# A change to a kernel

A Trainium2 kernel in raw Bass. Each change is traced through the code before it is run; then its result is given, and at the end why.

## The inputs

From the reference program:

~~~python
kernel_name = 'mk_gnn_ffn_d1_gnn_r8_481e9d'
~~~

The reference program's inputs, by name, type and shape:

~~~text
x: float32 [12500, 256]
src: int32 [200000]
dst: int32 [200000]
edge_weight: float32 [200000]
L0_gnn_W1: float32 [256, 256]
L0_gnn_b1: float32 [256]
L0_gnn_W2: float32 [256, 256]
L0_gnn_b2: float32 [256]
L0_ffn_W1: float32 [256, 1024]
L0_ffn_b1: float32 [1024]
L0_ffn_Wg: float32 [1024, 8]
L0_ffn_bg: float32 [8]
L0_ffn_Wd: float32 [8, 1024, 256]
L0_ffn_bd: float32 [8, 256]
~~~

## The kernel

This version passes the check below. Parts that the changes do not touch are left out, as marked.

~~~python
import concourse.bass as bass
from concourse import mybir
from contextlib import ExitStack
P = 128
def bass_gnn_then_routed_ffn(
    nc: bass.Bass,
    x: bass.AP,
    src: bass.AP,
    dst: bass.AP,
    edge_weight: bass.AP,
    gnn_W1: bass.AP,
    gnn_b1: bass.AP,
# ... lines 13 to 16 left out
    ffn_Wg: bass.AP,
    ffn_bg: bass.AP,
    ffn_Wd: bass.AP,
# ... lines 20 to 26 stand in the diff
    HID = ffn_W1.shape[1]
    NX = ffn_Wg.shape[1]
    KC = C // P
    KH = HID // P
    T = 4
    GE = T * P
    W = 96
    SLOTS = 8
    HALF = SLOTS // 2
    ITERS = -(-E // (GE * SLOTS))
    NG = ITERS * SLOTS
    NH = NG // HALF
    NB = -(-N // P)
    LAST = N - (NB - 1) * P
    NPAD = NB * P
    LEAD = 2
    DEPTH = 5
    AGG = NPAD + W
    GCH = -(-NG // P)
    TBL = NG + 8
    FULL_ROWS = E // GE
    LAST_EDGES = E - FULL_ROWS * GE
    BODY = (GCH - 1) * P
    TAILG = NG - BODY
    NT = NB + NX - 1
    QB = 4
    RING = 2 * QB
    LB = 7
    PAY = HID + C
    FAR = float(NT * P)
    PG = P + NX
    PERB = 512 // PG
    FUSED = 2 * PERB
# ... lines 60 to 76 stand in the diff
            return ctx.enter_context(nc.sbuf_tensor(name, shape, dt))
        def ps(name, shape):
            return ctx.enter_context(nc.psum_tensor(name, shape, f32))
        def sem(name):
            return ctx.enter_context(nc.semaphore(name))
        aggT = sb("aggT", [P, KC, AGG])
# ... lines 83 to 89 stand in the diff
        cur = sb("cur", [P, T])
        woff = sb("woff", [P, KWIN + 1])
        regs = sb("regs", [1, NH, 4], i32)
        wins = sb("wins", [1, NG, 2], i32)
        wg1 = sb("wg1", [P, KC, C])
        wg2 = sb("wg2", [P, KC, C])
        w1 = sb("w1", [P, KC, HID])
        identg = sb("identg", [P, KH, PG])
        b1col = sb("b1col", [P, KH])
        brow = sb("brow", [P, 2 * C + NX])
        zb = sb("zb", [P, C])
        ident = sb("ident", [P, P])
# ... lines 102 to 108 stand in the diff
        rstd = sb("rstd", [P, LNB, T])
        nmr = sb("nmr", [P, LNB, T])
        zeros = sb("zeros", [P, KC, P])
# ... lines 112 to 115 left out
        HT = work[:, 0:HID].rearrange("p (k n) -> p k n", k=KH)
        hid = work[:, HID:2 * HID].rearrange("p (k n) -> p k n", k=KH)
        payh = work[:, 2 * HID:3 * HID]
        w0 = 3 * HID
        xnT = work[:, w0:w0 + C].rearrange("p (k n) -> p k n", k=KC)
        xn2, x1, xb = (work[:, w0 + C * n:w0 + C * (n + 1)] for n in (1, 2, 3))
        hout = payh[:, 0:C]
        bstat = sb("bstat", [P, 6])
        bmv = sb("bmv", [P, 2])
        bstd = sb("bstd", [P, 2])
        lgpart = sb("lgpart", [P, 2, NX])
# ... lines 127 to 138 stand in the diff
            v = flat[:, n * RW:(n + 1) * RW]
            return (v if dt is f32 else v.bitcast(dt)).rearrange("p (c e) -> p c e", c=GCH)
        rdst_i, rsrc_i, rwgt, rdst, rsrc, rrel = table(0, i32), table(1, i32), table(2), table(3), table(4), table(5)
        def gvec(n, dt=f32):
            v = flat[:, 6 * RW + n * GCH:6 * RW + (n + 1) * GCH]
            return v if dt is f32 else v.bitcast(dt)
        def grow(n, dt=f32):
            v = work[0:1, n * GCH * P:(n + 1) * GCH * P]
# ... lines 147 to 157 left out
        payx = flat[:, o2 + QB * C:o2 + QB * C + QB * PAY].rearrange("p (b f) -> p b f", b=QB)
# ... lines 159 to 166 left out
        pA = ps("pA", [P, 2, 512])
# ... lines 168 to 171 left out
        pOV = pZ[:, C:C + KC * W]
        pROW = (pC[0:1, 0:NG], pC[0:1, 512:512 + NG], pT[0:1, 0:NG])
        pL = pT[:, 0:2 * NT]
        pF = pC[:, :].rearrange("p (b n) -> p b n", b=2)[:, :, 0:PERB * PG].rearrange("p b (c g) -> p b c g", g=PG)
        pLG = pA[:, 1, KC * W:KC * W + NX]
        block = ctx.enter_context(nc.Block())
# ... lines 178 to 184 stand in the diff
        s_tchain = sem("dve_table_step")
        s_float = sem("edge_rows_float")
        s_tT = sem("table_transposed")
# ... lines 188 to 192 left out
        s_xin = [sem(f"x_loaded_{i}") for i in range(SLOTS)]
        s_xst = [sem(f"xn_stored_{i}") for i in range(SLOTS)]
# ... lines 195 to 199 left out
        s_na = sem("normalised_by_act")
        s_np = sem("normalised_by_pool")
        s_aggclear = sem("aggT_cleared")
# ... lines 203 to 208 stand in the diff
        s_ovS = [sem(f"overflow_S_ready_{l}") for l in range(2)]
        s_ovmm = [sem(f"overflow_multiplied_{l}") for l in range(2)]
        s_ovadd = [sem(f"overflow_added_{l}") for l in range(2)]
        s_ovc = [sem(f"overflow_window_moved_{l}") for l in range(2)]
        s_stage = [sem(f"block_staged_{l}") for l in range(2)]
        s_z = [sem(f"Z_ready_{l}") for l in range(2)]
        s_zexp = [sem(f"Z_exp_ready_{l}") for l in range(2)]
# ... lines 216 to 222 stand in the diff
        s_xb = sem("x_block_loaded")
        s_tick = sem("dve_tick_step")
# ... lines 225 to 233 left out
        s_lgp = sem("logits_parts_ready")
        s_lg = sem("logits_copied")
# ... lines 236 to 242 stand in the diff
        s_oh = sem("choice_ready")
        s_rank = sem("ranks_ready")
# ... lines 245 to 260 left out
        def need(eng, semaphore, value):
            if isinstance(value, int) and value < 1:
                return
            eng.wait_ge(semaphore, value)
        def hold(eng, semaphore, value):
            if isinstance(value, int) and value < 1:
                return
            eng.wait_ge(semaphore, value)
            if not isinstance(value, int):
                eng.sem_inc(s_held[eng.engine], 1)
        class Steps:
            def __init__(self, eng, semaphore):
                self.eng, self.sem, self.base, self.n = eng, semaphore, 0, 0
            def then(self, ins, own=False):
                self.n += 1
                ins.then_inc(self.sem, 1)
                (hold if own else need)(self.eng, self.sem, self.base + self.n)
# ... lines 278 to 285 left out
        def block_of(j):
            return bass.ds(j * -P + (NB - 1) * P, P)
        def flows(k, j):
            return not isinstance(j, int) or j - k < NB
        def half_flags(eng, h):
            v = eng.value_load(regs[0:1, bass.ds(h, 1), 0], min_val=0, max_val=(1 << 17) - 1)
            return v >> 16, (v >> 8) & 255, v & 255
        def overflow_windows(eng, g):
            ws = eng.value_load(wins[0:1, bass.ds(g, 1), 0], min_val=0, max_val=NG * P)
            we = eng.value_load(wins[0:1, bass.ds(g, 1), 1], min_val=0, max_val=NG * P)
            return ws, we
        def ticks(eng, start, end, tick):
            with eng.If(start < end):
# ... lines 299 to 304 stand in the diff
                return x[bass.ds(c * (T * P), T * P), :].rearrange("(t p) f -> p t f", p=P)
            def xn_chunk(c):
                return xn_d[bass.ds(c * (T * P), T * P), :].rearrange("(t p) f -> p t f", p=P)
            AHEAD = SLOTS - 2
            for c in range(2):
                sp.dma_start(rows[:, c, :, :], x_chunk(c)).then_inc(s_xin[c], 16)
            sp.wait_ge(s_rows_clear, 3)
            for to, frm in ((rdst_i, dst), (rsrc_i, src), (rwgt, edge_weight)):
                sp.dma_start(to[:, 0:GCH - 1, :],
                             frm[0:BODY * GE].rearrange("(c p e) -> p c e", p=P, e=GE)).then_inc(s_rows, 16)
                sp.dma_start(to[0:FULL_ROWS - BODY, GCH - 1, :],
                             frm[BODY * GE:FULL_ROWS * GE].rearrange("(p e) -> p e", e=GE)).then_inc(s_rows, 16)
                sp.dma_start(to[FULL_ROWS - BODY:FULL_ROWS - BODY + 1, GCH - 1, 0:LAST_EDGES],
                             frm[FULL_ROWS * GE:E].rearrange("(a e) -> a e", a=1)).then_inc(s_rows, 16)
            for c in range(2, AHEAD):
                sp.dma_start(rows[:, c, :, :], x_chunk(c)).then_inc(s_xin[c], 16)
            for i in runs(sp, LNI):
                for s in range(SLOTS):
                    c = SLOTS * i + s
                    to = (s + AHEAD) % SLOTS
                    if not isinstance(i, int) or c + AHEAD <= LNC:
                        need(sp, s_xst[to], 16 * (i + 1 if s >= 2 else i))
                        if isinstance(i, int) and c + AHEAD == LNC:
                            sp.dma_start(rows[:, to, 0, :], x[LNC * T * P:(NB - 1) * P, :]).then_inc(s_xin[to], 16)
                            sp.dma_start(rows[0:LAST, to, 1, :], x[(NB - 1) * P:N, :]).then_inc(s_xin[to], 16)
                        else:
                            sp.dma_start(rows[:, to, :, :], x_chunk(c + AHEAD)).then_inc(s_xin[to], 16)
# ... lines 332 to 334 left out
                    sp.dma_start(xn_chunk(c), rows[:, s, :, :]).then_inc(s_xst[s], 16)
            sp.wait_ge(s_nd, LNC + 1)
            sp.wait_ge(s_na, LNC + 1)
            sp.dma_start(xn_d[LNC * T * P:(NB - 1) * P, :], rows[:, 0, 0, :]).then_inc(s_xst[0], 16)
            sp.dma_start(xn_d[(NB - 1) * P:N, :], rows[0:LAST, 0, 1, :]).then_inc(s_xst[0], 16)
            for to, frm in ((wg1, gnn_W1), (wg2, gnn_W2), (w1, ffn_W1),
                            (identg[:, :, P:PG], ffn_Wg)):
                sp.dma_start(to[:, :, :], frm.rearrange("(k p) n -> p k n", p=P)).then_inc(s_w, 16)
            for at, frm in ((0, gnn_b1), (C, gnn_b2), (2 * C, ffn_bg)):
                n = frm.shape[0]
                sp.dma_start(brow[:, at:at + n], frm.rearrange("(a n) -> a n", a=1).to_broadcast([P, n]))\
# ... lines 346 to 388 stand in the diff
                             ffn_Wd[:, k * P:(k + 1) * P, :].rearrange("x p c -> p x c")).then_inc(s_wd, 16)
            sp.dma_start(bd, ffn_bd.rearrange("x (a c) -> a (x c)", a=1).to_broadcast([P, NX * C])).then_inc(s_wd, 16)
            sp.wait_ge(s_out[0], 16 * (NT // QB + 1))
            for q in range(1, QB):
                sp.wait_ge(s_out[q], 16 * (NT // QB))
        @block.gpsimd
        def _(pool):
            pool.memset(rdst_i[0:TAILG, GCH - 1, :], N - 1).then_inc(s_rows_clear, 1)
            pool.memset(rsrc_i[0:TAILG, GCH - 1, :], 0).then_inc(s_rows_clear, 1)
            pool.memset(rwgt[0:TAILG, GCH - 1, :], 0.0).then_inc(s_rows_clear, 1)
            pool.memset(ones[:, :], 1.0).then_inc(s_const, 1)
            pool.wait_ge(s_const, 1)
            pool.affine_select(out=ident[:, :], in_=ones[:, :], compare_op=ALU.is_equal, fill=0.0, base=0,
                               pattern=[[-1, P]], channel_multiplier=1).then_inc(s_const, 1)
            pool.affine_select(out=flip[:, :], in_=ones[:, :], compare_op=ALU.is_equal, fill=0.0, base=-(P - 1),
                               pattern=[[1, P]], channel_multiplier=1).then_inc(s_const, 1)
            pool.affine_select(out=before[:, :], in_=ones[:, :], compare_op=ALU.is_gt, fill=0.0, base=0,
# ... lines 406 to 414 stand in the diff
            for i in runs(pool, LNI):
                for s in range(SLOTS):
                    c = SLOTS * i + s
                    hold(pool, s_nmr, c + 1)
# ... lines 419 to 437 stand in the diff
                                .then_inc(s_gath[layer][s], 16)
            for i in runs(pool, NB // (2 * LB)):
                for n in range(2):
                    c = 2 * i + n
                    hold(pool, s_lmm, c - 1)
                    hold(pool, s_in, c + 1)
# ... lines 444 to 454 stand in the diff
                pool.indirect_dma_start(out, bass.IndirectOffsetOnAxis(ids[:, r:r + 1], 0), obuf[:, q, :],
                                        None, bounds_check=N - 1, oob_is_err=False).then_inc(s_out[q], 16)
            for q in range(QB):
                gather(q, q, q)
            for i in runs(pool, NT // RING):
# ... lines 460 to 466 left out
        def _(act):
            def copy_table(n):
# ... lines 469 to 471 left out
                at = NG - c * P - cnt
# ... lines 473 to 475 left out
            def root(c, par, n):
                act.wait_ge(s_var, c + 1)
                act.activation(std[:, par, 0:n], mv[:, par, 0:n, 1], ACT.Sqrt, bias=epsc[:, :]).then_inc(s_std, 1)
            def normalise(c, slot, par, n):
                act.wait_ge(s_nmr, c + 1)
                for t in range(1, max(n - 1, 2)):
                    last = act.activation(rows[:, slot, t, :], rows[:, slot, t, :], ACT.Identity,
                                          bias=nmr[:, par, t:t + 1], scale=rstd[:, par, t:t + 1])
                last.then_inc(s_na, 1)
            for i in runs(act, LNI):
# ... lines 486 to 491 stand in the diff
                        normalise(c - 1, (s - 1) % SLOTS, (s - 1) % LNB, T)
            root(LNC, 0, LTAIL)
            normalise(LNC - 1, SLOTS - 1, LNB - 1, T)
            normalise(LNC, 0, 0, LTAIL)
            act.wait_ge(s_tcopied, 3 * GCH)
            act.wait_ge(s_const, NCONST)
            act.wait_ge(s_grow, 1)
            act.activation(aggT[:, 1, :], zeros[:, 0, 0:1].to_broadcast([P, AGG]), ACT.Copy).then_inc(s_aggclear, 1)
# ... lines 500 to 505 left out
            def exponent(layer, j):
                act.wait_ge(s_zb[layer], j + 2)
                act.wait_ge(s_elu[layer], j + 1)
# ... lines 509 to 511 left out
            def tick1(j, h):
                if flows(0, j):
                    stage_block(0, j, h)
                exponent(0, j)
# ... lines 516 to 521 stand in the diff
                if flows(1, j):
                    exponent(1, j)
                if flows(2, j):
                    act.wait_ge(s_var2, j + 1)
# ... lines 526 to 532 stand in the diff
                if flows(4, j):
# ... lines 534 to 547 stand in the diff
                tick2(j, None)
            act.wait_ge(s_dlog, 1)
# ... lines 550 to 561 left out
        def _(dve):
# ... lines 563 to 565 left out
            dve.wait_ge(s_const, 3)
            v.tensor_copy(identg[:, :, 0:P], ident[:, :].unsqueeze(1).to_broadcast([P, KH, P])).then_inc(s_const, 1)
            def tables():
                dve.wait_ge(s_rows, 9 * 16)
                parts = ((P, slice(0, GCH - 1)), (TAILG, slice(GCH - 1, GCH)))
                for n, c in parts:
                    v.tensor_copy(rsrc[0:n, c, :], rsrc_i[0:n, c, :]).then_inc(s_float, 1)
                    tc.then(v.tensor_copy(rdst[0:n, c, :], rdst_i[0:n, c, :]))
                LO, HI, D, Q = gvec(0), gvec(1), gvec(2), gvec(3)
                Di, Qi, NVi = gvec(5, i32), gvec(6, i32), gvec(7, i32)
                tc.then(v.memset(flat[:, 6 * RW:6 * RW + 2 * GCH], 0.0))
# ... lines 577 to 582 stand in the diff
                     .then_inc(s_float, 1)
                assert W == 96
# ... lines 585 to 593 left out
            def statistics(c, slot, par, n):
                for t in range(n):
                    last = v.bn_stats(stats[:, par, t, :], rows[:, slot, t, :])
                lnc.then(last, own=True)
                for t in range(n):
                    last = v.bn_aggr(mv[:, par, t, :], stats[:, par, t, :])
                last.then_inc(s_var, 1)
            def scales(c, slot, par, n):
                dve.wait_ge(s_std, c + 1)
                lnc.then(v.reciprocal(rstd[:, par, 0:n], std[:, par, 0:n]))
                v.scalar_tensor_tensor(out=nmr[:, par, 0:n], in0=mv[:, par, 0:n, 0], scalar=-1.0,
                                       in1=rstd[:, par, 0:n], op0=ALU.mult, op1=ALU.mult).then_inc(s_nmr, 1)
# ... lines 606 to 621 left out
            dve.wait_ge(s_xin[0], 16 * (LNI + 2))
            dve.wait_ge(s_na, LNC - (LNB - 1))
            dve.wait_ge(s_np, LNC - (LNB - 1))
            statistics(LNC, 0, 0, LTAIL)
            scales(LNC - 1, SLOTS - 1, LNB - 1, T)
            scales(LNC, 0, 0, LTAIL)
            def stage_idx(layer, h, half):
                v.tensor_copy(idx[:, half, :, :], tsrc[:, :, bass.ds(h * HALF, HALF)].rearrange("p t g -> p g t"))\
                 .then_inc(s_idx[layer], 1)
            dve.wait_ge(s_tcopied, 3 * GCH)
# ... lines 632 to 637 stand in the diff
            tc.then(v.tensor_copy(LOr[:, 0:NG], pROW[0]))
            tc.then(v.tensor_copy(HIr[:, 0:NG], pROW[1]))
            tc.then(v.tensor_copy(NVf[:, 0:NG], pROW[2]))
            tc.then(v.tensor_tensor_scan(INC[:, 0:NG], NVf[:, 0:NG], NVf[:, 0:NG], 0.0, ALU.add, ALU.bypass))
            tc.then(v.tensor_tensor(STA[:, 0:NG], INC[:, 0:NG], NVf[:, 0:NG], ALU.subtract))
            for r, frm in ((0, STA), (1, INC)):
                tc.then(v.tensor_copy(wins[0:1, :, r], frm[:, 0:NG]))
            LO4 = LOr[:, 0:NG].rearrange("o (h g) -> o h g", g=HALF)
# ... lines 646 to 675 left out
            for sm in (s_zb[0], s_zb[1], s_xn2, s_hb, s_elu[0], s_elu[1], s_var2, s_xTc, s_lg):
                dve.sem_inc(sm, 1)
            dve.sem_inc(s_o, 2)
            dve.wait_ge(s_const, NCONST)
            dve.wait_ge(s_tcopied, 3 * GCH)
# ... lines 681 to 683 left out
            def build_S(layer, g, half):
                dve.wait_ge(s_mm[layer], g + (SLOTS - 1))
                for t in range(T):
                    last = v.tensor_scalar(S[:, half, t, :], iota_w[:, :], tdst[:, t, bass.ds(g, 1)],
                                           twgt[:, t, bass.ds(g, 1)], ALU.is_equal, ALU.mult)
                last.then_inc(s_S[layer], 1)
            def overflow(layer, g, base):
                ws, we = overflow_windows(dve, g)
                with dve.If(ws < we):
                    with dve.Fori(ws, we) as w:
                        k = within(w - ws + 1, 1, KWIN)
                        v.tensor_scalar(cur[:, :], tdst[:, :, bass.ds(g, 1)].rearrange("p t g -> p (t g)"),
                                        woff[:, bass.ds(k, 1)], None, ALU.subtract).then_inc(s_ovc[layer], 1)
                        dve.wait_ge(s_ovc[layer], w + 1)
                        for t in range(T):
                            last = v.tensor_scalar(Sov[:, t, :], iota_w[:, :], cur[:, t:t + 1],
                                                   twgt[:, t, bass.ds(g, 1)], ALU.is_equal, ALU.mult)
                        last.then_inc(s_ovS[layer], 1)
                        dve.wait_ge(s_ovmm[layer], w + 1)
                        at = within(base + k * W, 0, N - 1)
# ... lines 704 to 707 left out
            def edges_half(layer, h, with_overflow):
                for u in range(HALF):
                    g = HALF * h + u
                    if u % 2 == 0:
                        pair = dve.value_load(regs[0:1, bass.ds(h, 1), 1 + u // 2], min_val=0,
                                              max_val=(1 << 2 * PACK) - 1)
                        bases = [nc.s_assert_within(one, 0, N - 1, skip_runtime_bounds_check_because=
                                                    "a dst is below the number of nodes")
                                 for one in (pair & ((1 << PACK) - 1), pair >> PACK)]
                    hold(dve, s_add[layer], g + 2)
                    if with_overflow:
                        overflow(layer, g, bases[u % 2])
                    dve.wait_ge(s_mm[layer], g + 1 + SLOTS)
                    to = aggT[:, :, bass.ds(bases[u % 2], W)]
                    v.tensor_tensor(to, to, pA[:, u % 2, 0:KC * W].rearrange("p (k n) -> p k n", k=KC), ALU.add)\
                     .then_inc(s_add[layer], 1)
                    build_S(layer, g + 2, u % 2)
            def z_biased(layer, j):
                dve.wait_ge(s_z[layer], j + 1)
                dve.wait_ge(s_zexp[layer], j + 1)
                dve.wait_ge(s_elu[layer], j + 1)
                v.tensor_tensor(zb[:, :], pZ[:, 0:C], brow[:, layer * C:(layer + 1) * C], ALU.add)\
                 .then_inc(s_zb[layer], 1)
            def elu(layer, j, to):
# ... lines 732 to 738 stand in the diff
            def tick1(j):
                z_biased(0, j)
                elu(0, j, hout).then_inc(s_elu[0], 1)
                if flows(0, j):
                    dve.wait_ge(s_blkclear, j + 1)
            bc = Steps(dve, s_tick)
            def tick2(j):
                bc.base, bc.n = 3 * j, 0
# ... lines 747 to 757 left out
                if flows(1, j):
                    bc.then(elu(1, j, zb[:, :]))
                if flows(2, j):
                    dve.wait_ge(s_std2, j + 2)
                    bc.then(v.reciprocal(bstd[:, 1:2], bstd[:, 0:1]))
                    dve.wait_ge(s_xT, j + 1)
# ... lines 764 to 770 stand in the diff
                    bc.then(v.bn_stats(bstat[:, :], x1), own=True)
                    v.bn_aggr(bmv[:, :], bstat[:, :]).then_inc(s_var2, 1)
                dve.wait_ge(s_payc, j + 2)
                hold(dve, s_log, j + 2)
# ... lines 775 to 778 left out
                v.tensor_tensor(LG[:, bass.ds(j * -1 + (NB - 1 + DEPTH), 1), :].rearrange("p b e -> p (b e)"), lgpart[:, 0, :],
                                lgpart[:, 1, :], ALU.add).then_inc(s_lg, 1)
            for layer in range(2):
                if layer:
# ... lines 783 to 789 stand in the diff
                for half in range(2):
                    build_S(layer, half, half)
                with dve.Fori(0, ITERS) as i:
                    for half in range(2):
                        h = 2 * i + half
                        ovf, start, end = half_flags(dve, h)
                        with dve.If(ovf > 0):
# ... lines 797 to 806 left out
            dve.wait_ge(s_lg, NB + DEPTH + 1)
            dve.wait_ge(s_mm[1], NG + SLOTS)
            lg = LG[:, 0:NB, :]
            DL, EX, SC, OH, CNT, INC, PL = (gate(n) for n in range(7))
# ... lines 811 to 831 left out
            HB = NB // 2
# ... lines 833 to 835 left out
            for e in range(NX):
                last = v.tensor_tensor_scan(INC[:, :, e], CNT[:, :, e], CNT[:, :, e], 0.0, ALU.add, ALU.bypass)
            gc.then(last)
            gc.then(v.tensor_tensor(PL, INC, CNT, ALU.subtract))
            n_e, tiles, ends, starts, first = (zexp[:, 8 * n:8 * n + NX] for n in range(5))
# ... lines 841 to 850 left out
            for n in range(2):
                half = PL[:, n * HB:(n + 1) * HB, :]
# ... lines 853 to 888 left out
            def stage_ids(t, r):
                v.tensor_copy(ids[:, r:r + 1], lists[:, 0, bass.ds(t, 1)]).then_inc(s_ids, 1)
# ... lines 891 to 898 left out
            def output(t, q):
                ec = dve.value_load(etab[0:1, bass.ds(t, 1)], min_val=0, max_val=(NX - 1) * C)
                dve.wait_ge(s_y, t + 3)
                v.tensor_tensor(obuf[:, q, :], pA[:, q % 2, 0:C], bd[:, bass.ds(ec, C)], ALU.add).then_inc(s_yb, 1)
                dve.wait_ge(s_yb, t + 1)
                v.scalar_tensor_tensor(out=obuf[:, q, :], in0=obuf[:, q, :], scalar=lists[:, 1, bass.ds(t, 1)],
                                       in1=payx[:, q, HID:PAY], op0=ALU.mult, op1=ALU.add).then_inc(s_o, 1)
# ... lines 906 to 914 left out
            dve.wait_ge(s_out[0], 16 * (NT // QB))
            output(NT - 1, 0)
        @block.tensor
        def _(pe):
            mm = nc.tensor.matmul
            for layer in range(2):
                pe.sem_inc(s_mm[layer], SLOTS)
            pe.wait_ge(s_const, 3)
            pe.wait_ge(s_gvec, 1)
            for c in range(GCH):
                cnt = P if c < GCH - 1 else TAILG
                at = NG - c * P - cnt
                for to, vector in zip(pROW, (gvec(0), gvec(1), gvec(3))):
                    last = mm(to[:, at:at + cnt], vector[0:cnt, c:c + 1], flip[0:cnt, P - cnt:P],
                              start=True, stop=True)
            last.then_inc(s_grow, 1)
            pe.wait_ge(s_float, 2 + GCH)
            pe.wait_ge(s_rows, 9 * 16)
            n = 0
            for rowtable in (rrel, rsrc, rwgt):
                for c in range(GCH):
                    cnt = P if c < GCH - 1 else TAILG
                    need(pe, s_tcopied, n - 1)
                    for t in range(T):
                        at = (n % 2) * 512 + t * P
                        last = mm(pB[:, at:at + cnt], rowtable[0:cnt, c, t * P:(t + 1) * P],
                                  flip[0:cnt, P - cnt:P], start=True, stop=True)
                    last.then_inc(s_tT, 1)
                    n += 1
            pe.wait_ge(s_tcopied, 3 * GCH)
            pe.wait_ge(s_regs, 1)
            pe.wait_ge(s_const, NCONST)
# ... lines 947 to 956 stand in the diff
                wg = (wg1, wg2)[layer]
                pe.wait_ge(s_stage[layer], j + 2)
                pe.wait_ge(s_zb[layer], j + 2)
                for k in range(KC):
                    last = mm(pZ[:, 0:C], stage[:, k, :], wg[:, k, :], start=(k == 0), stop=(k == KC - 1))
                last.then_inc(s_z[layer], 1)
            def tick1(j):
                z_part(0, j)
            def tick2(j):
                if flows(4, j - 1):
                    pe.wait_ge(s_gelu, j + 1)
                pe.wait_ge(s_payc, j + 1)
# ... lines 969 to 972 left out
                for m in range(FUSED, KH):
                    at = C + (m - FUSED) * P
                    last = nc.tensor.transpose(pT[:, at:at + P], HT[:, m, :], ident[:, :])
                last.then_inc(s_hback, 1)
                for m in range(FUSED, KH):
                    last = mm(pLG, HT[:, m, :], identg[:, m, P:PG], start=(m == FUSED), stop=(m == KH - 1))
                last.then_inc(s_log, 1)
                if flows(3, j):
                    pe.wait_ge(s_hb, j + 2)
                    for m in range(KH):
                        for k in range(KC):
                            last = mm(pB[:, m * P:(m + 1) * P], w1[:, k, m * P:(m + 1) * P], xnT[:, k, :],
                                      start=(k == 0), stop=(k == KC - 1))
                    last.then_inc(s_hT, 1)
                if flows(0, j):
                    z_part(1, j)
                if flows(2, j):
                    pe.wait_ge(s_xn2, j + 2)
                    pe.wait_ge(s_payc, j + 2)
                    for k in range(KC):
# ... lines 993 to 1022 stand in the diff
            pe.wait_ge(s_payc, NB + DEPTH + 1)
            pe.wait_ge(s_hb, NB + 5)
            HB = NB // 2
            for to, what in ((pB, before), (pC, ones)):
                for n in range(2):
                    last = mm(to[:, n * 512:n * 512 + HB * NX], what[:, :],
                              gate(3)[:, n * HB:(n + 1) * HB, :].rearrange("p b e -> p (b e)"), start=True, stop=True)
            last.then_inc(s_rank, 1)
            pe.wait_ge(s_xTc, NB + 3)
            for i in runs(pe, NB // (2 * LB)):
                for n in range(2):
                    pe.wait_ge(s_tile, 2 * i + n + 1)
                    pe.wait_ge(s_tgate, 2 * i + n + 1)
                    for k in range(LB):
                        outer = isinstance(i, int)
                        last = mm(pL, lane_is[:, n, k, :], tile_is[:, n, k, :, :].rearrange("p v n -> p (v n)"),
                                  start=(outer and i == 0 and n == 0 and k == 0),
                                  stop=(outer and i > 0 and n == 1 and k == LB - 1))
                    last.then_inc(s_lmm, 1)
            pe.wait_ge(s_wd, 16 * (KH + 1))
            pe.wait_ge(s_etr, 1)
            def transpose_tile(i, q):
                pe.wait_ge(s_pg[q], 16 * (i + 1))
                for m in range(KH):
                    last = nc.tensor.transpose((pB, pC)[q % 2][:, m * P:(m + 1) * P],
                                               payx[:, q, m * P:(m + 1) * P], ident[:, :])
                last.then_inc(s_eT, 1)
            def expert(t, q):
# ... lines 1051 to 1054 left out
                for m in range(KH):
                    last = mm(pA[:, q % 2, 0:C], HTx[:, q % 2, m, :], wdk[:, m, bass.ds(ec, C)],
                              start=(m == 0), stop=(m == KH - 1))
                last.then_inc(s_y, 1)
# ... lines 1059 to 1082 left out
~~~

## The check

Each version is built for the chip and then run in the instruction-level simulator with its race detector on. The run must end, and the outputs must be finite and agree with the reference within bounds. A version can fail by a data race, a semaphore race, a deadlock, NaN or inf, wrong values, a read of memory that it has not written, or a refusal by the build. The simulator fills memory that was never written with NaN and refuses most reads of bytes that still belong to an earlier tile.

## Change 1, to the kernel above

~~~diff
--- before.py
+++ after.py
@@ -20,7 +20,7 @@
     ffn_bd: bass.AP,
     out: bass.AP,
 ):
-    f32, i32 = mybir.dt.float32, mybir.dt.int32
+    f32, i32, i16, u8 = mybir.dt.float32, mybir.dt.int32, mybir.dt.int16, mybir.dt.uint8
     ALU, ACT, AX = mybir.AluOpType, mybir.ActivationFunctionType, mybir.AxisListType
     N, C = x.shape
     E = dst.shape[0]
@@ -60,17 +60,24 @@
     EPS = 1e-5
     PACK = 14
     KWIN = (N - 1) // W
+    XT = T - 1
+    XSP, XACT, XREGS = 88, 40, 32
+    XPAD = 2 * SLOTS
+    ROWB = 4 * C
     LNC = NB // T
     LNI = LNC // SLOTS
     LNB = 4
     LTAIL = NB - LNC * T
     assert NH - 1 + LEAD >= NB
+    assert N < (1 << 15) and XSP + XACT == P and FULL_ROWS >= NG - SLOTS and NG - SLOTS == BODY
     assert SLOTS == 2 * HALF and HALF == 4 and NB < 256 and NPAD < (1 << PACK)
     assert NB % (2 * LB) == 0 and C + (KH - FUSED) * P <= 512 and 0 < TAILG <= 32 and FULL_ROWS > BODY
     assert LNC == LNI * SLOTS and SLOTS % LNB == 0 and 3 * GCH <= LNC and LTAIL == 2 and NT % RING == 1 and NH < P
     xn_d = nc.dram_tensor("xn_scratch", [N, C], f32, kind="Internal").ap()
-    h1_d = nc.dram_tensor("h1_scratch", [NPAD, C], f32, kind="Internal").ap()
-    pay_d = nc.dram_tensor("pay_scratch", [NPAD, PAY], f32, kind="Internal").ap()
+    h1_d = nc.dram_tensor("h1_scratch", [NPAD + P, C], f32, kind="Internal").ap()
+    pay_d = nc.dram_tensor("pay_scratch", [NPAD + DEPTH * P, PAY], f32, kind="Internal").ap()
+    xp_d = nc.dram_tensor("x_padded", [NPAD, C], f32, kind="Internal").ap()
+    xoff_d = nc.dram_tensor("row_offsets", [XPAD + NG, P], i32, kind="Internal").ap()
     ctx = ExitStack()
     with ctx:
         def sb(name, shape, dt=f32):
@@ -83,7 +90,7 @@
         rows = sb("rows", [P, SLOTS, T, C])
         tdst = sb("tdst", [P, T, TBL])
         twgt = sb("twgt", [P, T, TBL])
-        tsrc = sb("tsrc", [P, T, TBL])
+        tsrc = sb("tsrc", [P, T, TBL], i16)
         idx = sb("idx", [P, 2, HALF, T], i32)
         S = sb("S", [P, 2, T, W])
         Sov = sb("Sov", [P, T, W])
@@ -102,7 +109,6 @@
         flip = sb("flip", [P, P])
         ones = sb("ones", [P, P])
         before = sb("before", [P, P])
-        iota_w = sb("iota_w", [P, W])
         stats = sb("stats", [P, LNB, T, 6])
         mv = sb("mv", [P, LNB, T, 2])
         std = sb("std", [P, LNB, T])
@@ -127,12 +133,14 @@
         LG = sb("LG", [P, NB + DEPTH, NX])
         epsc = sb("epsc", [P, 1])
         prefer = sb("prefer", [P, NX])
-        tnum = sb("tnum", [P, NT])
         iota_p = sb("iota_p", [P, P])
+        iota_w, tnum = iota_p[:, 0:W], iota_p[:, 0:NT]
         node = sb("node", [P, NB])
         lists = sb("lists", [P, 2, NT])
         ids = sb("ids", [P, RING], i32)
         etab = sb("etab", [1, NT], i32)
+        xrow = sb("xrow", [P, C])
+        xoff = [sb(f"xoff_{e}", [1, n], i32) for e, n in (("sp", XSP), ("act", XACT))]
         flat = aggT[:, :, :].rearrange("p k n -> p (k n)")
         RW = GCH * GE
         def table(n, dt=f32):
@@ -178,7 +186,7 @@
         s_held = {e.engine: sem(f"held_{n}") for n, e in
                   (("sync", nc.sync), ("pool", nc.gpsimd), ("dve", nc.vector), ("act", nc.scalar))}
         s_const = sem("constants_ready")
-        NCONST = 12
+        NCONST = 10
         s_rows_clear = sem("edge_rows_padded")
         s_rows = sem("edge_rows_loaded")
         s_w = sem("weights_loaded")
@@ -203,6 +211,11 @@
         s_blkclear = sem("aggT_block_cleared")
         s_idx = [sem(f"indices_staged_{l}") for l in range(2)]
         s_gath = [[sem(f"rows_gathered_{l}_{i}") for i in range(SLOTS)] for l in range(2)]
+        s_xoff = sem("row_offsets_ready")
+        s_xoffst = sem("row_offsets_stored")
+        s_xpad = sem("x_padded_stored")
+        s_ring = [[sem(f"row_offsets_loaded_{l}_{e}") for e in ("sp", "act")] for l in range(2)]
+        s_xrow = [[sem(f"single_rows_loaded_{l}_{e}") for e in ("sp", "act")] for l in range(2)]
         s_S = [sem(f"S_ready_{l}") for l in range(2)]
         s_mm = [sem(f"group_multiplied_{l}") for l in range(2)]
         s_add = [sem(f"group_added_{l}") for l in range(2)]
@@ -216,7 +229,6 @@
         s_zb = [sem(f"Z_biased_{l}") for l in range(2)]
         s_zneg = [sem(f"Z_negative_part_{l}") for l in range(2)]
         s_elu = [sem(f"elu_ready_{l}") for l in range(2)]
-        s_free = [sem(f"elu_store_done_{l}") for l in range(2)]
         s_eln = [sem(f"elu_step_{l}") for l in range(2)]
         s_h1st = sem("h1_stored")
         s_x1st = sem("x1_stored")
@@ -236,7 +248,6 @@
         s_hback = sem("hidden_transposed_back")
         s_payc = sem("hidden_rows_copied")
         s_payst = sem("hidden_rows_stored")
-        s_payfree = sem("hidden_rows_store_done")
         s_gate = sem("dve_gate_step")
         s_dlog = sem("logits_less_max_ready")
         s_gexp = sem("gate_exp_ready")
@@ -299,6 +310,49 @@
                 with eng.Fori(start, end) as j:
                     tick(nc.s_assert_within(j, 0, NB - 1, skip_runtime_bounds_check_because=
                                             "the table's last end is the number of blocks"))
+        def pairs(eng, body):
+            with eng.Fori(0, ITERS // 2) as q:
+                for par in range(2):
+                    body(2 * q + par, par)
+            body(ITERS - 1, (ITERS - 1) % 2)
+        def source_stored(eng, layer):
+            if layer == 0:
+                eng.wait_ge(s_xst[0], 16 * (LNI + 2))
+                for s in range(1, SLOTS):
+                    eng.wait_ge(s_xst[s], 16 * LNI)
+            else:
+                eng.wait_ge(s_h1st, 16 * (NB + 2))
+        def row_buffer(par):
+            return xrow[:, :] if par else rows[:, SLOTS - 1, XT, :]
+        def load_offsets(eng, layer, who, i):
+            n, lane = (XSP, XACT)[who], (0, XSP)[who]
+            row = i * -SLOTS + (XPAD + NG - SLOTS)
+            eng.dma_start(xoff[who][:, :], xoff_d[bass.ds(row, 1), lane:lane + n]).then_inc(s_ring[layer][who], 16)
+        def single_rows(eng, layer, who, i, par, first, last):
+            n, lane = (XSP, XACT)[who], (0, XSP)[who]
+            source = (xn_d, h1_d)[layer].rearrange("n c -> (n c)").bitcast(u8)
+            to = row_buffer(par).bitcast(u8)
+            for at in range(first, last, XREGS):
+                upto = min(at + XREGS, last)
+                if at == 0:
+                    hold(eng, s_mm[layer], SLOTS * i + 1)
+                    hold(eng, s_ring[layer][who], 16 * (i + 1))
+                _, values = nc.values_load_multi_w_load_instructions(
+                    xoff[who][0:1, at:upto], engines=[eng.engine], min_val=0, max_val=(N - 1) * ROWB,
+                    skip_runtime_bounds_check_because="a src is a node's number")
+                if at == 0:
+                    hold(eng, s_xrow[layer][who], 16 * (i * n + 1))
+                if upto == n:
+                    load_offsets(eng, layer, who, i + 1)
+                for k, v in enumerate(values, lane + at):
+                    eng.dma_start(to[k:k + 1, :], source[bass.ds(v, ROWB)].rearrange("(a n) -> a n", a=1))\
+                       .then_inc(s_xrow[layer][who], 16)
+        def start_rows(eng, layer, who):
+            eng.sem_inc(s_xrow[layer][who], 16)
+            if layer:
+                eng.wait_ge(s_ring[0][who], 16 * (ITERS + 1))
+            load_offsets(eng, layer, who, 0)
+            source_stored(eng, layer)
         @block.sync
         def _(sp):
             def x_chunk(c):
@@ -346,43 +400,12 @@
                   .then_inc(s_w, 16)
             with nc.allow_non_contiguous_dma(reason="1024 bias values, once"):
                 sp.dma_start(b1col[:, :], ffn_b1.rearrange("(k p) -> p k", p=P)).then_inc(s_w, 16)
-            sp.sem_inc(s_free[0], 1)
-            sp.wait_ge(s_elu[0], 2)
-            sp.sem_inc(s_free[0], 1)
-            with sp.Fori(0, NB) as b:
-                sp.wait_ge(s_elu[0], b + 3)
-                sp.dma_start(h1_d[block_of(b), :], hout).then_inc(s_h1st, 16)
-                sp.wait_ge(s_h1st, 16 * (b + 1))
-                sp.sem_inc(s_free[0], 1)
-            sp.sem_inc(s_free[1], 1)
-            sp.sem_inc(s_payfree, 1)
-            sp.wait_ge(s_elu[1], 1)
-            def load_x(j):
-                if isinstance(j, int) and j == 0:
-                    sp.dma_start(xb[0:LAST, :], x[(NB - 1) * P:N, :]).then_inc(s_xb, 16)
-                else:
-                    sp.dma_start(xb, x[block_of(j), :]).then_inc(s_xb, 16)
-            load_x(0)
-            def blocks_io(j, load=None, x1_rows=True, hidden_rows=True):
-                if x1_rows or load is not None:
-                    sp.wait_ge(s_elu[1], j + 2)
-                if load is not None:
-                    load()
-                if x1_rows:
-                    sp.dma_start(pay_d[block_of(j - 1), HID:PAY], x1).then_inc(s_x1st, 16)
-                    sp.wait_ge(s_x1st, 16 * j)
-                sp.sem_inc(s_free[1], 1)
-                sp.wait_ge(s_payc, j + 2)
-                if hidden_rows:
-                    sp.dma_start(pay_d[block_of(j - DEPTH), 0:HID], payh).then_inc(s_payst, 16)
-                    sp.wait_ge(s_payst, 16 * (j - DEPTH + 1))
-                sp.sem_inc(s_payfree, 1)
-            for j in range(DEPTH):
-                blocks_io(j, lambda: load_x(j), x1_rows=j > 0, hidden_rows=False)
-            with sp.Fori(DEPTH, NB) as j:
-                blocks_io(j, lambda: load_x(j))
-            for j in range(NB, NB + DEPTH):
-                blocks_io(j, x1_rows=j == NB)
+            sp.dma_start(xp_d[0:N, :], x[:, :]).then_inc(s_xpad, 16)
+            sp.dma_start(xp_d[N:NPAD, :], x[0:NPAD - N, :]).then_inc(s_xpad, 16)
+            sp.wait_ge(s_xoffst, 3 * 16)
+            for layer in range(2):
+                start_rows(sp, layer, 0)
+                pairs(sp, lambda i, par: single_rows(sp, layer, 0, i, par, 0, XSP))
             sp.wait_ge(s_stage[1], NB + 1)
             for k in range(KH):
                 sp.dma_start(wdk[:, k, :].rearrange("p (x c) -> p x c", x=NX),
@@ -406,9 +429,9 @@
                                pattern=[[1, P]], channel_multiplier=-1).then_inc(s_const, 1)
             for t in (tdst, twgt, tsrc):
                 pool.memset(t[:, :, NG:TBL], 0.0).then_inc(s_tbl_clear, 1)
-            for to, pattern, base, per_lane in ((iota_w, [[1, W]], 0, 0), (woff, [[W, KWIN + 1]], 0, 0),
+            for to, pattern, base, per_lane in ((woff, [[W, KWIN + 1]], 0, 0),
                                                 (prefer, [[-1, NX]], NX, 0), (iota_p, [[1, P]], 0, 0),
-                                                (tnum, [[1, NT]], 0, 0), (node, [[P, NB]], 0, 1)):
+                                                (node, [[P, NB]], 0, 1)):
                 pool.iota(to[:, :], pattern, base=base, channel_multiplier=per_lane,
                           allow_small_or_imprecise_dtypes=True).then_inc(s_const, 1)
             pool.memset(zeros[:, :, :], 0.0).then_inc(s_const, 1)
@@ -419,19 +442,14 @@
                     pool.tensor_scalar(rows[:, s, T - 1, :], rows[:, s, T - 1, :], mv[:, s % LNB, T - 1, 0:1],
                                        rstd[:, s % LNB, T - 1:T], ALU.subtract, ALU.mult).then_inc(s_np, 1)
             for layer, source in ((0, xn_d), (1, h1_d)):
-                if layer == 0:
-                    pool.wait_ge(s_xst[0], 16 * (LNI + 2))
-                    for s in range(1, SLOTS):
-                        pool.wait_ge(s_xst[s], 16 * LNI)
-                else:
-                    pool.wait_ge(s_h1st, 16 * NB)
+                source_stored(pool, layer)
                 with pool.Fori(0, ITERS) as i:
                     for s in range(SLOTS):
                         g = SLOTS * i + s
                         if s % HALF == 0:
                             hold(pool, s_idx[layer], 2 * i + s // HALF + 1)
                         hold(pool, s_mm[layer], g + 1)
-                        for t in range(T):
+                        for t in range(XT if s == SLOTS - 1 else T):
                             at = idx[:, s // HALF, s % HALF, t:t + 1]
                             pool.indirect_dma_start(rows[:, s, t, :], None, source,
                                                     bass.IndirectOffsetOnAxis(at, 0))\
@@ -444,11 +462,11 @@
                     pool.tensor_tensor(tile_is[:, n, :, 1, :], in_tile[:, n, :, :],
                                        per_node(4)[:, bass.ds(c * LB, LB)].unsqueeze(2).to_broadcast([P, LB, NT]),
                                        ALU.mult).then_inc(s_tgate, 1)
-            pool.wait_ge(s_payst, 16 * NB)
-            pool.wait_ge(s_x1st, 16 * NB)
+            pool.wait_ge(s_payst, 16 * (NB + DEPTH + 1))
+            pool.wait_ge(s_x1st, 16 * (NB + 2))
             def gather(t, q, r):
                 hold(pool, s_ids, t + 1)
-                pool.indirect_dma_start(payx[:, q, :], None, pay_d,
+                pool.indirect_dma_start(payx[:, q, :], None, pay_d[0:NPAD, :],
                                         bass.IndirectOffsetOnAxis(ids[:, r:r + 1], 0)).then_inc(s_pg[q], 16)
             def scatter(t, q, r):
                 hold(pool, s_o, t + 3)
@@ -486,6 +504,14 @@
                 for s in range(SLOTS):
                     c = SLOTS * i + s
                     root(c, s % LNB, T)
+                    if isinstance(c, int) and c == LNC - SLOTS:
+                        act.wait_ge(s_xoff, 2)
+                        act.dma_start(xoff_d[XPAD:XPAD + BODY, :].rearrange("(c p) e -> p c e", p=P),
+                                      rsrc_i[:, 0:GCH - 1, XT * P:T * P]).then_inc(s_xoffst, 16)
+                        act.dma_start(xoff_d[XPAD + BODY:XPAD + NG, :],
+                                      rsrc_i[0:TAILG, GCH - 1, XT * P:T * P]).then_inc(s_xoffst, 16)
+                        act.wait_ge(s_const, NCONST)
+                        act.dma_start(xoff_d[0:XPAD, :].bitcast(f32), zeros[0:XPAD, 0, :]).then_inc(s_xoffst, 16)
                     if isinstance(c, int) and c >= LNC - 3 * GCH:
                         copy_table(c - (LNC - 3 * GCH))
                     if not (isinstance(c, int) and c == 0):
@@ -516,6 +542,8 @@
                 if flows(0, j):
                     hold(act, s_stage[0], j + 2)
                     act.activation(aggT[:, :, block_of(j)], zeros[:, :, :], ACT.Copy).then_inc(s_blkclear, 1)
+                act.wait_ge(s_elu[0], j + 2)
+                act.dma_start(h1_d[block_of(j - 1), :], hout).then_inc(s_h1st, 16)
             def tick2(j, h):
                 if flows(0, j):
                     stage_block(1, j, h)
@@ -526,7 +554,7 @@
                     act.wait_ge(s_xn2, j + 1)
                     act.activation(bstd[:, 0:1], bmv[:, 1:2], ACT.Sqrt, bias=epsc[:, :]).then_inc(s_std2, 1)
                 act.wait_ge(s_hback, j + 2)
-                act.wait_ge(s_payfree, j + 1)
+                act.wait_ge(s_payst, 16 * (j + 1))
                 act.activation(payh[:, 0:FUSED * P].rearrange("p (b c n) -> p b c n", b=2, n=P), pF[:, :, :, 0:P],
                                ACT.Copy)
                 act.activation(payh[:, FUSED * P:], pT[:, C:C + (KH - FUSED) * P], ACT.Copy).then_inc(s_payc, 1)
@@ -534,14 +562,32 @@
                     act.wait_ge(s_hb, j + 2)
                     act.wait_ge(s_log, j + 2)
                     act.activation(HT, hid, ACT.Gelu).then_inc(s_gelu, 1)
+                act.wait_ge(s_payc, j + 2)
+                act.dma_start(pay_d[block_of(j - DEPTH), 0:HID], payh).then_inc(s_payst, 16)
+                if flows(1, j):
+                    act.wait_ge(s_elu[1], j + 2)
+                    act.dma_start(pay_d[block_of(j - 1), HID:PAY], x1).then_inc(s_x1st, 16)
+                if flows(0, j):
+                    act.dma_start(xb, xp_d[block_of(j), :]).then_inc(s_xb, 16)
             for sm in (s_stage[0], s_zexp[0], s_stage[1], s_zexp[1], s_std2, s_gelu, s_payc):
                 act.sem_inc(sm, 1)
+            for sm in (s_h1st, s_x1st, s_payst):
+                act.sem_inc(sm, 16)
+            def iteration(layer, i, par):
+                for half in range(2):
+                    if not isinstance(i, int):
+                        single_rows(act, layer, 1, i + 1, 1 - par, half * XACT // 2, (half + 1) * XACT // 2)
+                    h = 2 * i + half
+                    _, start, end = half_flags(act, h)
+                    ticks(act, start, end, lambda j: (tick1, tick2)[layer](j, h))
+            act.wait_ge(s_xoffst, 3 * 16)
+            act.wait_ge(s_xpad, 2 * 16)
             for layer in range(2):
-                with act.Fori(0, ITERS) as i:
-                    for half in range(2):
-                        h = 2 * i + half
-                        _, start, end = half_flags(act, h)
-                        ticks(act, start, end, lambda j: (tick1, tick2)[layer](j, h))
+                start_rows(act, layer, 1)
+                if layer:
+                    act.dma_start(xb, xp_d[block_of(0), :]).then_inc(s_xb, 16)
+                single_rows(act, layer, 1, 0, 0, 0, XACT)
+                pairs(act, lambda i, par: iteration(layer, i, par))
                 if layer == 0:
                     tick1(NB, None)
             for j in range(NB, NB + DEPTH):
@@ -577,6 +623,9 @@
                 for n, c in parts:
                     v.tensor_reduce(LO[0:n, c], rdst[0:n, c, :], axis=AX.X, op=ALU.min)
                     tc.then(v.tensor_reduce(HI[0:n, c], rdst[0:n, c, :], axis=AX.X, op=ALU.max))
+                for n, c in parts:
+                    mine = rsrc_i[0:n, c, XT * P:T * P]
+                    v.tensor_scalar(mine, mine, ROWB.bit_length() - 1, None, ALU.logical_shift_left).then_inc(s_xoff, 1)
                 for c in range(GCH):
                     n = P if c < GCH - 1 else TAILG
                     v.tensor_scalar(rrel[0:n, c, :], rdst[0:n, c, :], LO[0:n, c:c + 1], None, ALU.subtract)\
@@ -632,6 +681,7 @@
             for half in range(2):
                 stage_idx(0, half, half)
             dve.wait_ge(s_grow, 1)
+            dve.wait_ge(s_xoffst, 3 * 16)
             v.memset(aggT[:, 0, :], 0.0).then_inc(s_aggclear, 1)
             dve.wait_ge(s_grow, 1)
             LOr, HIr, NVf, INC, STA = grow(1, i32), grow(0), grow(2), grow(3), grow(4)
@@ -732,7 +782,7 @@
                 dve.wait_ge(s_zexp[layer], j + 2)
                 v.tensor_scalar(zexp[:, :], zexp[:, :], -1.0, None, ALU.add).then_inc(s_eln[layer], 1)
                 if layer == 0:
-                    dve.wait_ge(s_free[0], j + 1)
+                    dve.wait_ge(s_h1st, 16 * (j + 1))
                 dve.wait_ge(s_eln[layer], j + 1)
                 return v.scalar_tensor_tensor(out=to, in0=zb[:, :], scalar=0.0, in1=zexp[:, :],
                                               op0=ALU.max, op1=ALU.add)
@@ -764,7 +814,7 @@
                     v.tensor_scalar(xn2, x1, bmv[:, 0:1], bstd[:, 1:2], ALU.subtract, ALU.mult).then_inc(s_xn2, 1)
                 if flows(1, j):
                     dve.wait_ge(s_xb, 16 * (j + 1))
-                    dve.wait_ge(s_free[1], j + 1)
+                    dve.wait_ge(s_x1st, 16 * (j + 1))
                     dve.wait_ge(s_xn2, j + 2)
                     v.tensor_tensor(x1, zb[:, :], xb, ALU.add).then_inc(s_elu[1], 1)
                     dve.wait_ge(s_elu[1], j + 2)
@@ -783,7 +833,7 @@
                     dve.wait_ge(s_blkclear, NB)
                     dve.wait_ge(s_w, 8 * 16)
                     for s in range(SLOTS):
-                        dve.wait_ge(s_gath[0][s], 16 * T * ITERS)
+                        dve.wait_ge(s_gath[0][s], 16 * (T if s < SLOTS - 1 else XT) * ITERS)
                     for half in range(2):
                         stage_idx(layer, half, half)
                 dve.sem_inc(s_add[layer], 2)
@@ -947,10 +997,11 @@
             for sm in (s_xT, s_hT, s_z[0], s_z[1], s_log, s_hback):
                 pe.sem_inc(sm, 1)
             pe.sem_inc(s_y, 2)
-            def products(slot, Sx, to, semaphore):
+            def products(slot, par, Sx, to, semaphore):
                 for k in range(KC):
                     for t in range(T):
-                        last = mm(to[:, k * W:(k + 1) * W], rows[:, slot, t, k * P:(k + 1) * P], Sx[:, t, :],
+                        edge = row_buffer(par) if slot == SLOTS - 1 and t == XT else rows[:, slot, t, :]
+                        last = mm(to[:, k * W:(k + 1) * W], edge[:, k * P:(k + 1) * P], Sx[:, t, :],
                                   start=(t == 0), stop=(t == T - 1))
                 last.then_inc(semaphore, 1)
             def z_part(layer, j):
@@ -993,30 +1044,36 @@
                         last = nc.tensor.transpose(pT[:, k * P:(k + 1) * P], xn2[:, k * P:(k + 1) * P], ident[:, :])
                     last.then_inc(s_xT, 1)
                 pe.wait_ge(s_lg, j + 2)
-            def edges_half(layer, i, h, half, with_overflow):
+            def edges_half(layer, i, par, h, half, with_overflow):
                 for u in range(HALF):
                     s, g = half * HALF + u, HALF * h + u
-                    pe.wait_ge(s_gath[layer][s], 16 * T * (i + 1))
+                    if s == SLOTS - 1:
+                        pe.wait_ge(s_gath[layer][s], 16 * XT * (i + 1))
+                        for who, n in enumerate((XSP, XACT)):
+                            pe.wait_ge(s_xrow[layer][who], 16 * (i * n + n + 1))
+                    else:
+                        pe.wait_ge(s_gath[layer][s], 16 * T * (i + 1))
                     if with_overflow:
                         ws, we = overflow_windows(pe, g)
                         with pe.If(ws < we):
                             with pe.Fori(ws, we) as w:
                                 pe.wait_ge(s_ovS[layer], w + 1)
-                                products(s, Sov, pOV, s_ovmm[layer])
+                                products(s, par, Sov, pOV, s_ovmm[layer])
                     pe.wait_ge(s_S[layer], g + 1)
                     pe.wait_ge(s_add[layer], g + 1)
-                    products(s, S[:, s % 2, :, :], pA[:, s % 2, :], s_mm[layer])
+                    products(s, par, S[:, s % 2, :, :], pA[:, s % 2, :], s_mm[layer])
             pe.wait_ge(s_w, 8 * 16)
+            def iteration(layer, i, par):
+                for half in range(2):
+                    h = 2 * i + half
+                    ovf, start, end = half_flags(pe, h)
+                    with pe.If(ovf > 0):
+                        edges_half(layer, i, par, h, half, True)
+                    with pe.Else():
+                        edges_half(layer, i, par, h, half, False)
+                    ticks(pe, start, end, (tick1, tick2)[layer])
             for layer in range(2):
-                with pe.Fori(0, ITERS) as i:
-                    for half in range(2):
-                        h = 2 * i + half
-                        ovf, start, end = half_flags(pe, h)
-                        with pe.If(ovf > 0):
-                            edges_half(layer, i, h, half, True)
-                        with pe.Else():
-                            edges_half(layer, i, h, half, False)
-                        ticks(pe, start, end, (tick1, tick2)[layer])
+                pairs(pe, lambda i, par: iteration(layer, i, par))
             for j in range(NB, NB + DEPTH):
                 tick2(j)
             pe.wait_ge(s_oh, 1)
~~~

### Trace

1. Hunks in order.
- Dtypes i16 and u8 are added.
- Constants XT, XSP, XACT, XREGS, XPAD, ROWB and asserts are added. h1_d and pay_d grow, and xp_d and xoff_d are new.
- tsrc becomes int16. iota_w and tnum become slices of iota_p. xrow and xoff are new.
- NCONST goes from 12 to 10.
- s_xoff, s_xoffst, s_xpad, s_ring and s_xrow are added. s_free and s_payfree are removed.
- Helpers pairs, source_stored, row_buffer, load_offsets, single_rows and start_rows are added.
- SP loses the h1, x1, payh and xb transfers and gains the padding copies and row loads.
- Pool drops two iotas and the fourth gather of slot 7, and its final waits change.
- ACT gains the offset stores, the block stores and loads, and 40 rows per trip.
- DVE gains a shift and new waits. PE takes slot 7, t=3 from alternating buffers.

2. Sizes. LTAIL=2, LNC a multiple of 8, NB a multiple of 14 and NB<256 leave NB=98, so LNC=24 and LNI=3. NT%8==1 fits NX=8 and NT=105. HID=1024, C=256, KH=8 and KC=2 fit the asserts. BODY==NG-8 gives TAILG=8; NH<128 and NH+1>=98 give NG=392, NH=98, ITERS=49, GCH=4. ROWB=1024, so the shift is 10. The tnum slice 0:105 and the iota_w slice 0:96 both fit in 128 columns and hold the old values, since iota_p has pattern `[[1, P]]` and multiplier 0.

3. Does NCONST match? ones, ident, flip and before give 4; woff, prefer, iota_p and node give 4; zeros and identg give 2. The sum is 10.

4. Does slot 7 fetch the right row? The flip matmul maps group g to edge row NG-1-g. For g=8i+7 that is 384-8i. load_offsets uses -8i+16+384, which is that row plus XPAD. Trip 0 reads 400, trip 48 reads 16, and the prefetch for 49 reads row 8, which ACT filled with zeros. Columns XT*P..T*P are the lanes of t=3. SP covers lanes 0..87 and ACT 88..127 through `lane + at`.

5. The shift writes rsrc_i in place. The float copy rsrc was made earlier in the same DVE stream, and each tc.then behind it waited. PE transposes rsrc, so indices in tsrc stay unshifted and below 12544, which int16 holds. Raw-bit shifts are exact on the 32-bit lane, as the Trainium skill states under DVE raw-bit mode. ACT waits `s_xoff, 2` before storing. copy_table(0) at c=12 already needs the tables, whose last s_float increments follow the shift. No cycle forms.

6. Who destroys rsrc_i next? The tables take 6*2048 words plus vectors, about 12320, inside the first aggT half of 12640. DVE clears that half only after `s_xoffst, 3 * 16`. ACT clears the other half. No overlap is left.

7. pairs: q runs 0..23 and gives i=0..47, then body(48, 0). PE, SP and ACT agree on parity; ACT in trip i loads i+1 into 1-par. The buffer for i+1 was last read by group 8i-1. The hold is s_mm >= 8(i+1)+1 with an initial 8, so 8i+1 groups are done. SP's hold for i is the same formula. At i=0 the initial 8 passes; in layer 0 source_stored has waited for slot 7's stores. In layer 1 the buffer was read by group 391 of layer 0. s_h1st=16*100 needs the store after DVE's tick1(98), and DVE adds group 391 only after its s_mm. That orders it.

8. Row semaphore: initial 16, then 88 or 40 rows of 16. PE waits 16*(i*n+n+1), exactly all rows through i; the issuer starts i only at 16*(i*n+1). No later row can fill a missing count. SP's last value is 16*(49*88+1)=69008. Is there a limit at 65535? The Trainium skill gives no width for semaphores, so this stays a small doubt.

9. Ring: load i+1 is issued after the last chunk's values are in registers (SP chunks 32, 32, 24; ACT 20, 20, or 32, 8 at the start). The wait 16*(i+1) counts loads 0..i. Fifty loads per layer match `16 * (ITERS + 1)`. ACT makes none for its static i=48, having issued load 49 in trip 47.

10. Could ACT's new hold deadlock? In trip i it waits for PE's group 8i, before the ticks of that half. PE issues edges before ticks; group 8i needs pool slot 0, DVE's S and earlier adds, none of which need ACT's current trip. Group 8i+7 needs rows ACT issued in trip i-1. It progresses.

11. h1 path. s_h1st starts at 16. ACT tick1(j) waits s_elu[0] >= j+2 and stores block j-1; DVE's elu(j) waits 16*(j+1), which is the previous store. j=0 stores rows 12544..12671, inside NPAD+P. j=0..98 gives 99 stores, total 16*100=16*(NB+2). DVE's later wait on s_blkclear is satisfied before ACT's store wait, so the order is sound.

12. x1 and xb. The start loads block 0 (s_xb=16). At j=0 DVE uses it for the dummy block and raises s_elu[1] to 2; ACT stores x1 to the pad and reloads block 0 (32). At j=1 DVE takes block 0 properly. At j=97 block 97 is loaded, and it is used at 98. Every overwrite of xb follows s_elu[1] >= j+2. x1 stores number 99, giving 16*(NB+2) as Pool waits. xp_d rows 12500..12543 are filled, and ACT waited `s_xpad, 2 * 16`.

13. payh. ACT waits 16*(j+1) before writing, then s_payc >= j+2 before storing. j=0 reaches row block 102, ending at NPAD+5*128. 103 stores plus the initial count give 16*104=16*(NB+DEPTH+1), Pool's wait. hout lies in payh, but ACT passed all of s_h1st before layer 1.

14. SP lost its waits for payh and x1 before loading wdk and bd. Remaining is `s_stage[1], NB + 1`, meaning every aggT block is staged. The declaration of wdk and the gate buffers are left out. Sizes 16384+2048+1024+5120 words fit flat's 25280, consistent with wdk lying in aggT, which the stage wait guards. The lines do not prove it for bd.

15. Other counts: slot 7 has 3 gathers, matched by PE's `16 * XT * (i + 1)` and by DVE's end wait. SBUF shrinks: tsrc saves 3200 bytes, iota_w and tnum 804, against 1024+352+160 added. Semaphores grow by eight net; the total cannot be formed. 32 values in registers at once on ACT also rests on unseen limits.

16. Weighing. Every count and alternating buffer agrees. The riskiest new access is the row load into rows[:, 7, 3, :] or xrow, closed by the s_mm hold and by PE's s_xrow wait. What remains is SP's earlier wdk load, the semaphore size and the register budget. The forecast is a pass.

Verdict before the run: it passes the check (chance of passing: 75 in 100).

### Result

The version failed with a semaphore race.

~~~text
SemaphoreRace: The program ends on core 0 but no engine of the core is ordered after these semaphore increments. Wait for each on core 0 before the program ends (a plain Pool drain also waits for Pool's own DMAs):
  semaphore $164 row_offsets_loaded_1_sp: SP (I-1956) (incremented it to 800)
  semaphore $165 row_offsets_loaded_1_act: Activation (I-4467) (incremented it to 800)
~~~

## Trying a fix

The message names both layer 1 offset semaphores at 800: `$164`, issued by SP, and `$165`, issued by Activation. Each layer calls `load_offsets` once in `start_rows` and once for each i = 0..48, so 50 loads raise the semaphore to 16 * 50 = 800. `single_rows` waits for at most 16 * (48 + 1) = 784, which leaves the prefetch for trip 49 unwaited. In layer 0 the `if layer` wait in `start_rows` catches it; after layer 1 nothing does. Change 1 added these loads. A repair has to supply a wait for 800 on each semaphore before the program ends. Placing it on the issuing engine, after its last `pairs`, is enough. The other new DMA semaphores have printed waits for their totals: `s_xrow` on PE, `s_xb` on DVE, `s_xpad` on ACT, and `s_payst` and `s_x1st` on Pool.

~~~diff
--- before.py
+++ after.py
@@ -407,4 +407,5 @@
                 start_rows(sp, layer, 0)
                 pairs(sp, lambda i, par: single_rows(sp, layer, 0, i, par, 0, XSP))
+            sp.wait_ge(s_ring[1][0], 16 * (ITERS + 1))
             sp.wait_ge(s_stage[1], NB + 1)
             for k in range(KH):
@@ -593,4 +594,5 @@
             for j in range(NB, NB + DEPTH):
                 tick2(j, None)
+            act.wait_ge(s_ring[1][1], 16 * (ITERS + 1))
             act.wait_ge(s_dlog, 1)
             act.activation(gate(1), gate(0), ACT.Exp).then_inc(s_gexp, 1)
~~~

Each new wait asks for exactly 800, the value printed, and follows every load that raises its semaphore, so it counts all increments and cannot block. No memory or semaphore is added. The report comes from the end of the program and lists only these two, so the simulated run itself appears to have ended. A comparison of the outputs that comes after it could still fail, but the trace found no wrong data path. A pass is likely. Chance of passing: 91 in 100.

The patched version passed the check.

The pass confirms that the two final waits order the end after every offset load of layer 1. It was not run on a chip. The patch cures the fault; SP's `wdk` load and ACT's wait on `s_dlog` now come after that order. That a repair "has to supply a wait for 800" is too strict: in layer 1 SP could instead skip its surplus load at the static i = 48, where its hold for 784 would then reach the total; this was not run. "The other new DMA semaphores" is wrong for `s_xb`, `s_payst` and `s_x1st`, which are older; the new `s_xoffst` is awaited at its total, 48.

## Why change 1 failed

The rule comes from the message: every DMA's increment must have some engine ordered after it before the program ends. Before the change there were no offset loads to cover, and no `s_ring`.

The surplus load fetches the zero row of `xoff_d` into `xoff`, which nobody reads afterwards, and much work follows it. Whether a late increment could harm a chip run, for instance the next kernel, stays open; not run.

The trace in hindsight. Step 9 went wrong. It counted "Fifty loads per layer" and matched them to `16 * (ITERS + 1)`, but did not ask in which layer that wait runs. The line is guarded by `if layer:` and names `s_ring[0]`, so it covers layer 0 alone. Listing the last wait for every new semaphore in both layers would have shown it. The kernel already closes its final stores that way, with `sp.wait_ge(s_out[0], 16 * (NT // QB + 1))`.

Step 9 is right that ACT "makes none for its static i=48": ACT loads the rows for i = 48 in loop trip 47, and that call issues load 49, counted from 0. The total of 50 stands.

Step 16's "Every count and alternating buffer agrees" was thus too wide. Its doubts about semaphore size and register budget are not what the message reports, and the patched version still counts SP's rows to 69008.

To carry over. When a change prefetches one item past the last use, check for each layer's semaphore that some engine is ordered after its last increment before the program ends, not only that the buffer's reuse is guarded. A wait for the final total does this; for Pool's own DMAs a plain Pool drain does too, as the message says. The rule holds for every DMA's increment, not only for a prefetch.
